# A change to a kernel

A Trainium2 kernel in raw Bass. Each change is traced through the code before it is run; then its result is given, and at the end why.

## The inputs

The reference program's inputs, by name, type and shape:

~~~text
L0_attn_x: float32 [4, 4096, 512]
L0_attn_Wq: float32 [512, 512]
L0_attn_bq: float32 [512]
L0_attn_Wk: float32 [512, 512]
L0_attn_bk: float32 [512]
L0_attn_Wv: float32 [512, 512]
L0_attn_bv: float32 [512]
L0_attn_Wo: float32 [512, 512]
L0_attn_bo: float32 [512]
L0_ffn_weight: float32 [512, 512]
L0_ffn_bias: float32 [512]
~~~

## The kernel

This version passes the check below.

~~~python
from contextlib import ExitStack
import concourse.bass as bass
from concourse import mybir
F32 = mybir.dt.float32
F32R = mybir.dt.float32r
FP8 = mybir.dt.float8e4
ALU = mybir.AluOpType
ACT = mybir.ActivationFunctionType
AX_X = mybir.AxisListType.X
P = 128
NSEQ, LEN, D = 4, 4096, 512
HEADS, DH = 16, 32
G = D // P
HPG = P // DH
TILES = LEN // P
ROWS = NSEQ * P
BLOCK = 32
NBLK = D // BLOCK
FP6_MAX = 7.5
MX_EPS = 1e-30
DEN_EPS = 1e-6
LN_EPS = 1e-5
FP8_SHIFT = 64.0
WORK0, WORK1, DEN, ATT = range(4)
BANK_ORDER = [
    (("k", 0), WORK0), (("o", 3), WORK1), (("xd", 0), ATT), (("k", 1), WORK0), (("k", 2), WORK1),
    (("f", 0), WORK0), (("k", 3), WORK1), (("q", 0), WORK0), (("xd", 1), ATT), (("q", 1), WORK1),
    (("q", 2), WORK0), (("xd", 2), ATT), (("q", 3), WORK1), (("den", 0), DEN), (("f", 1), WORK0),
    (("xd", 3), ATT), (("f", 2), WORK1), (("kn", 0), ATT), (("f", 3), WORK0),
    (("bc", 0), WORK1), (("bc", 1), ATT), (("v", 0), DEN), (("bc", 2), WORK1), (("bc", 3), ATT),
    (("x", 0), WORK0), (("kn", 1), WORK1), (("att", 0), ATT), (("st", 0), WORK0),
    (("v", 1), DEN), (("x", 1), WORK1), (("o", 0), WORK0), (("att", 1), ATT), (("st", 1), WORK1),
    (("kn", 2), WORK0), (("v", 2), DEN), (("x", 2), WORK1), (("o", 1), WORK0), (("att", 2), ATT), (("st", 2), WORK1),
    (("kn", 3), WORK0), (("v", 3), DEN), (("x", 3), WORK1), (("o", 2), WORK0), (("att", 3), ATT), (("st", 3), WORK1),
]
BANK_OF = dict(BANK_ORDER)
STAGES = [stage for stage, _ in BANK_ORDER]
HALVES = 2
HROWS = ROWS // HALVES
SEL_END = (HALVES - 1) * 32 + (G - 1) * HPG
def tile_of(stage):
    name, n = stage
    if name in ("xd", "f") or stage == ("o", 3):
        return -1
    return 1 if name == "x" else 0
def count(tile, n, per=4):
    return tile * per + n + 1
def build(nc, x, wq, wk, wv, wo, wf, bq, bk, bv, bo, bf, consts, out):
    ctx = ExitStack()
    with ctx:
        def sb(name, shape, dt=F32):
            return ctx.enter_context(nc.sbuf_tensor(name, shape, dt))
        def sem(name):
            return ctx.enter_context(nc.semaphore(name))
        w_hi = {m: sb(f"w{m}_hi", [P, G, D], F32R) for m in "qkvof"}
        w_lo = {m: sb(f"w{m}_lo", [P, G, D], F32R) for m in "qkvof"}
        bias_q = sb("bias_q", [P, G])
        bias_k = sb("bias_k", [P, G])
        minus_bias_q = sb("minus_bias_q", [P, G])
        minus_bias_k = sb("minus_bias_k", [P, G])
        bias_v = sb("bias_v", [P, D])
        bias_o = sb("bias_o", [P, D])
        bias_f = sb("bias_f", [P, D])
        ident = sb("ident", [P, P])
        causal = sb("causal", [P, P])
        den_sel = sb("den_sel", [P, SEL_END + P], F32R)
        bc_sel = sb("bc_sel", [P, G, HALVES, P], F32R)
        minus_half = sb("minus_half", [P, 1])
        x_in = sb("x_in", [P, 2, D])
        xn = sb("xn", [P, D])
        xT_hi = sb("xT_hi", [P, G, ROWS], F32R)
        xT_lo = sb("xT_lo", [P, G, ROWS], F32R)
        exp_t = sb("exp_t", [P, 2, ROWS])
        KT = sb("KT", [P, G, ROWS])
        QT = sb("QT", [P, G, ROWS])
        V = sb("V", [P, NSEQ, D])
        kc = sb("kc", [P, G, ROWS])
        carry = sb("carry", [P, G, NSEQ])
        kcq_hi = sb("kcq_hi", [P, 2, ROWS], F32R)
        kcq_lo = sb("kcq_lo", [P, 2, ROWS], F32R)
        rden = sb("rden", [P, HROWS], F32R)
        Kn = sb("Kn", [P, D])
        A = sb("A", [P, HPG, G, P])
        S = sb("S", [P, NSEQ, G, P])
        oT_hi = sb("oT_hi", [P, G, P], F32R)
        oT_lo = sb("oT_lo", [P, G, P], F32R)
        x_res = sb("x_res", [P, NSEQ, D])
        o_buf = sb("o_buf", [P, 2, D])
        q8 = sb("q8", [P, NSEQ, D], FP8)
        amax = sb("amax", [P, NSEQ, NBLK])
        xs = sb("xs", [P, NSEQ, NBLK])
        rxs = sb("rxs", [P, NSEQ, NBLK])
        xd = sb("xd", [P, D])
        xdT_hi1 = sb("xdT_hi1", [P, G, P], F32R)
        xdT_lo1 = sb("xdT_lo1", [P, G, P], F32R)
        xdT_hi = [oT_hi[:], xdT_hi1[:]]
        xdT_lo = [oT_lo[:], xdT_lo1[:]]
        f_buf = sb("f_buf", [P, 2, D])
        F_PLACE = [0, 1, 0, 2]
        f_out = [f_buf[:, 0, :], f_buf[:, 1, :], f_buf[:, 0, :], xd[:]]
        norms = ("x", "o", "r", "f")
        bn = {n: sb(f"bn_{n}", [P, NSEQ, 6]) for n in norms}
        mv = {n: sb(f"mv_{n}", [P, NSEQ, 2]) for n in norms}
        ve = {n: sb(f"ve_{n}", [P, NSEQ]) for n in norms}
        rs = {n: sb(f"rs_{n}", [P, NSEQ]) for n in norms}
        shift = {n: sb(f"shift_{n}", [P, NSEQ]) for n in norms}
        w_amax = sb("w_amax", [P, G * NBLK])
        work = [ctx.enter_context(nc.psum_tensor(f"work{n}", [P, D], F32)) for n in range(2)]
        den_bank = ctx.enter_context(nc.psum_tensor("den_bank", [P, ROWS], F32))
        att_bank_flat = ctx.enter_context(nc.psum_tensor("att_bank", [P, D], F32))
        att_bank = att_bank_flat[:].rearrange("p (g t) -> p g t", g=G)
        score_bank = [ctx.enter_context(nc.psum_tensor(f"score{j}", [P, G, P], F32)) for j in range(HPG)]
        loaded = sem("loaded")
        x_in_loaded = [sem(f"x_in_loaded{n}") for n in range(2)]
        x_res_loaded = [sem(f"x_res_loaded{n}") for n in range(NSEQ)]
        f_place_free = [sem(f"f_place_free{n}") for n in range(3)]
        half_set = sem("half_set")
        w8_set = sem("w8_set")
        passed = sem("passed")
        set_act = sem("set_act")
        set_dve = sem("set_dve")
        set_pe = sem("set_pe")
        x_tr = sem("x_tr")
        k_mm = sem("k_mm")
        q_mm = sem("q_mm")
        v_mm = sem("v_mm")
        den_mm = sem("den_mm")
        bc_mm = sem("bc_mm")
        kn_tr = sem("kn_tr")
        score_mm = sem("score_mm")
        att_mm = sem("att_mm")
        st_mm = sem("st_mm")
        o_mm = sem("o_mm")
        xd_tr = sem("xd_tr")
        f_mm = sem("f_mm")
        xT_hi_set = sem("xT_hi_set")
        k_clamped = sem("k_clamped")
        q_clamped = sem("q_clamped")
        k_act = sem("k_act")
        q_act = sem("q_act")
        exp_done = {m: sem(f"exp_done_{m}") for m in "kq"}
        kcq_hi_set = sem("kcq_hi_set")
        kn_set = sem("kn_set")
        oT_hi_set = sem("oT_hi_set")
        xdT_hi_set = sem("xdT_hi_set")
        seen = {n: sem(f"seen_{n}") for n in norms}
        joined = {n: sem(f"joined_{n}") for n in norms}
        var_set = {n: sem(f"var_set_{n}") for n in norms}
        xn_set = sem("xn_set")
        xT_set = sem("xT_set")
        k_set = sem("k_set")
        scanned = sem("scanned")
        kc_set = sem("kc_set")
        q_set = sem("q_set")
        v_set = sem("v_set")
        den_clamped = sem("den_clamped")
        den_inverted = sem("den_inverted")
        rden_rounded = sem("rden_rounded")
        rden_set = sem("rden_set")
        qn_set = sem("qn_set")
        a_set = sem("a_set")
        oT_set = sem("oT_set")
        s_set = sem("s_set")
        o_biased = sem("o_biased")
        o_normed = sem("o_normed")
        r_normed = sem("r_normed")
        amax_set = sem("amax_set")
        xs_set = sem("xs_set")
        rxs_set = sem("rxs_set")
        q8_set = sem("q8_set")
        xdT_set = sem("xdT_set")
        f_biased = sem("f_biased")
        f_normed = sem("f_normed")
        rs_set = {n: sem(f"rs_set_{n}") for n in norms}
        rstd_set = {n: sem(f"rstd_set_{n}") for n in norms}
        kcq_set = sem("kcq_set")
        kcq_lo_set = sem("kcq_lo_set")
        r_set = sem("r_set")
        xd_set = sem("xd_set")
        out_set = sem("out_set")
        STAGE = {"k": KT, "q": QT, "v": V, "o": kc}
        W_DRAM = {"k": wk, "q": wq, "v": wv, "o": wo}
        N_SETUP = 4 + 1 + 2 + 3 + 2 + 2
        freed = {"x": (xT_set, 4), "k": (k_act, 4), "q": (q_act, 4), "v": (v_set, 4), "bc": (qn_set, 4),
                 "kn": (kn_set, 4), "st": (s_set, 4), "o": (o_biased, 4), "xd": (xdT_set, 4),
                 "f": (f_biased, 4), "att": (oT_set, 4), "den": (den_clamped, 1)}
        def wait_apart(engine, semaphore, value):
            engine.wait_ge(semaphore, value)
            engine.sem_inc(passed, 1)
        def bank(stage):
            return [work[0], work[1], den_bank, att_bank_flat][BANK_OF[stage]]
        def had_before(stage, here, before):
            at = STAGES.index(stage)
            for back in range(1, at + len(STAGES) + 1):
                turns, other = (at - back) // len(STAGES), STAGES[(at - back) % len(STAGES)]
                if BANK_OF[other] == BANK_OF[stage] and tile_of(other) in (before if turns else here):
                    return other, turns
            return None
        block = ctx.enter_context(nc.Block())
        @block.sync
        def _(sp):
            for s in f_place_free:
                sp.sem_inc(s, 16)
            for m in "kqvo":
                sp.dma_start(STAGE[m][:], W_DRAM[m]).then_inc(loaded, 16)
            sp.dma_start(A[:].rearrange("p j g t -> p (j g t)"), wf).then_inc(loaded, 16)
            sp.dma_start(bias_q[:], bq).then_inc(loaded, 16)
            sp.dma_start(bias_k[:], bk).then_inc(loaded, 16)
            for dst, src in ((bias_v, bv), (bias_o, bo), (bias_f, bf)):
                sp.dma_start(dst[:], src.to_broadcast([P, D])).then_inc(loaded, 16)
            sp.dma_start(ident[:], consts[:, 0:P]).then_inc(loaded, 16)
            sp.dma_start(causal[:], consts[:, P:2 * P]).then_inc(loaded, 16)
            sp.dma_start(xd[:, 0:SEL_END + P], consts[:, 2 * P:2 * P + SEL_END + P]).then_inc(loaded, 16)
            sp.dma_start(exp_t[:].rearrange("p u r -> p (u r)"),
                         consts[:, 3 * P + SEL_END:3 * P + SEL_END + HALVES * D]).then_inc(loaded, 16)
            def load_x(tile, b):
                slot = b % 2
                if b >= 2:
                    sp.wait_ge(xn_set, count(tile, b - 2))
                elif not (isinstance(tile, int) and tile == 0):
                    sp.wait_ge(xn_set, count(tile - 1, b + 2))
                sp.dma_start(x_in[:, slot, :], x[b, bass.ts(tile, P), :]).then_inc(x_in_loaded[slot], 16)
            def load_res(tile, b):
                if not (isinstance(tile, int) and tile == 0):
                    sp.wait_ge(out_set, count(tile - 1, b))
                sp.dma_start(x_res[:, b, :], x[b, bass.ts(tile, P), :]).then_inc(x_res_loaded[b], 16)
            def store(tile, b):
                sp.wait_ge(out_set, count(tile, b))
                sp.dma_start(out[b, bass.ts(tile, P), :], f_out[b]).then_inc(f_place_free[F_PLACE[b]], 16)
            def turn(i, prev, cur, nxt):
                if nxt:
                    load_x(i + 1, 0)
                    load_x(i + 1, 1)
                for b in range(NSEQ):
                    if prev:
                        store(i - 1, b)
                    if cur:
                        load_res(i, b)
                    if nxt and b >= 2:
                        load_x(i + 1, b)
            for b in range(NSEQ):
                load_x(0, b)
            turn(0, False, True, True)
            with sp.Fori(1, TILES - 1) as i:
                turn(i, True, True, True)
            turn(TILES - 1, True, True, False)
            turn(TILES, True, False, False)
            for place, s in enumerate(f_place_free):
                sp.wait_ge(s, 16 * (1 + F_PLACE.count(place) * TILES))
        @block.tensor
        def _(pe):
            pe.wait_ge(set_dve, 4)
            for g in range(G):
                if g >= 2:
                    pe.wait_ge(set_dve, 4 + g - 1)
                for c in range(G):
                    last = nc.tensor.transpose(work[g % 2][:, c * P:(c + 1) * P],
                                               A[:, c, g, :], ident[:])
                last.then_inc(set_pe, 1)
            pe.wait_ge(set_dve, 9)
            pe.wait_ge(set_act, 1)
            def take(i, stage, here, before):
                found = had_before(stage, here, before)
                if found is None:
                    return
                other, turns = found
                reader, per = freed[other[0]]
                pe.wait_ge(reader, count(i + turns + tile_of(other), other[1], per))
            def product3(dst, st_hi, st_lo, mv_hi, mv_lo, groups=range(G)):
                for c in groups:
                    nc.tensor.matmul(dst, st_hi(c), mv_hi(c), start=(c == 0), stop=False)
                    nc.tensor.matmul(dst, st_hi(c), mv_lo(c), start=False, stop=False)
                    last = nc.tensor.matmul(dst, st_lo(c), mv_hi(c), start=False, stop=(c == G - 1))
                return last
            def by_feature(m, g):
                cols = slice(g * P, (g + 1) * P)
                return product3(bank((m, g))[:], lambda c: w_hi[m][:, c, cols], lambda c: w_lo[m][:, c, cols],
                                lambda c: xT_hi[:, c, :], lambda c: xT_lo[:, c, :])
            def by_row(m, b, hi, lo, cols, groups=range(G)):
                return product3(bank((m, b))[:], lambda c: hi[:, c, cols], lambda c: lo[:, c, cols],
                                lambda c: w_hi[m][:, c, :], lambda c: w_lo[m][:, c, :], groups)
            def transposes(stage, src):
                for g in range(G):
                    last = nc.tensor.transpose(bank(stage)[:, g * P:(g + 1) * P], src(g), ident[:])
                return last
            def turn(i, here, before):
                prev, cur, nxt = -1 in here, 0 in here, 1 in here
                def k(g):
                    if cur:
                        take(i, ("k", g), here, before)
                        if g == 0:
                            pe.wait_ge(xT_set, count(i, 3))
                        by_feature("k", g).then_inc(k_mm, 1)
                def q(g):
                    if cur:
                        take(i, ("q", g), here, before)
                        by_feature("q", g).then_inc(q_mm, 1)
                def v(b, c):
                    if cur:
                        if c == 0:
                            take(i, ("v", b), here, before)
                        last = by_row("v", b, xT_hi, xT_lo, slice(b * P, (b + 1) * P), [c])
                        if c == G - 1:
                            last.then_inc(v_mm, 1)
                def den(g):
                    if cur:
                        if g == 0:
                            take(i, ("den", 0), here, before)
                        pe.wait_ge(kcq_lo_set, count(i, g))
                        for u in range(HALVES):
                            window = SEL_END - 32 * u - HPG * g
                            sel = den_sel[:, window:window + P]
                            half = slice(u * HROWS, (u + 1) * HROWS)
                            nc.tensor.matmul(den_bank[:, 0:HROWS], sel, kcq_hi[:, g % 2, half],
                                             start=(g == 0 and u == 0), stop=False)
                            last = nc.tensor.matmul(den_bank[:, 0:HROWS], sel, kcq_lo[:, g % 2, half],
                                                    start=False, stop=(g == G - 1 and u == HALVES - 1))
                        last.then_inc(den_mm, 1)
                def bc(g):
                    if cur:
                        take(i, ("bc", g), here, before)
                        if g == 0:
                            pe.wait_ge(rden_set, count(i, 0, 1))
                        for u in range(HALVES):
                            last = nc.tensor.matmul(bank(("bc", g))[:, u * HROWS:(u + 1) * HROWS],
                                                    bc_sel[:, g, u, :], rden[:], start=True, stop=True)
                        last.then_inc(bc_mm, 1)
                def scores(b, g):
                    if cur:
                        cols = slice(b * P, (b + 1) * P)
                        if b == 0:
                            pe.wait_ge(qn_set, count(i, g))
                        for j in range(HPG):
                            rows = slice(j * DH, (j + 1) * DH)
                            if g == 0 and (b > 0 or not isinstance(i, int) or i > 0):
                                pe.wait_ge(a_set, count(i, b * HPG + j, 16) - HPG)
                            last = nc.tensor.matmul(score_bank[j][:, g, :], KT[rows, g, cols], QT[rows, g, cols],
                                                    start=True, stop=True)
                            if g == G - 1:
                                last.then_inc(score_mm, 1)
                def kn(b):
                    if cur:
                        take(i, ("kn", b), here, before)
                        transposes(("kn", b), lambda g: KT[:, g, b * P:(b + 1) * P]).then_inc(kn_tr, 1)
                def attend(b):
                    if cur:
                        pe.wait_ge(a_set, count(i, b * HPG + HPG - 1, 16))
                        pe.wait_ge(v_set, count(i, b))
                        if not isinstance(i, int) or i > 0:
                            pe.wait_ge(s_set, count(i - 1, b))
                        take(i, ("att", b), here, before)
                        for g in range(G):
                            nc.tensor.matmul(att_bank[:, g, :], S[:, b, g, :], QT[:, g, b * P:(b + 1) * P],
                                             start=True, stop=False, skip_group_check=True)
                            for j in range(HPG):
                                feats = slice((g * HPG + j) * DH, (g * HPG + j + 1) * DH)
                                last = nc.tensor.matmul(att_bank[j * DH:(j + 1) * DH, g, :], V[:, b, feats],
                                                        A[:, j, g, :], start=False, stop=True,
                                                        skip_group_check=True)
                        last.then_inc(att_mm, 1)
                def state(b):
                    if cur:
                        take(i, ("st", b), here, before)
                        pe.wait_ge(kn_set, count(i, b))
                        for g in range(G):
                            for j in range(HPG):
                                feats = slice((g * HPG + j) * DH, (g * HPG + j + 1) * DH)
                                last = nc.tensor.matmul(bank(("st", b))[j * DH:(j + 1) * DH, g * DH:(g + 1) * DH],
                                                        Kn[:, feats], V[:, b, feats], start=True, stop=True)
                        last.then_inc(st_mm, 1)
                def x_transposes(b):
                    if nxt:
                        take(i, ("x", b), here, before)
                        pe.wait_ge(xn_set, count(i + 1, b))
                        transposes(("x", b), lambda g: xn[:, g * P:(g + 1) * P]).then_inc(x_tr, 1)
                def o(tile, b):
                    take(i, ("o", b), here, before)
                    pe.wait_ge(oT_set, count(tile, b))
                    by_row("o", b, oT_hi, oT_lo, slice(0, P)).then_inc(o_mm, 1)
                def xd_transposes(b):
                    if prev:
                        take(i, ("xd", b), here, before)
                        pe.wait_ge(xd_set, count(i - 1, b))
                        transposes(("xd", b), lambda g: xd[:, g * P:(g + 1) * P]).then_inc(xd_tr, 1)
                def f(b):
                    if prev:
                        take(i, ("f", b), here, before)
                        pe.wait_ge(xdT_set, count(i - 1, b))
                        by_row("f", b, xdT_hi[b % 2], xdT_lo[b % 2], slice(0, P)).then_inc(f_mm, 1)
                k(0)
                if prev:
                    o(i - 1, 3)
                xd_transposes(0)
                k(1)
                k(2)
                f(0)
                k(3)
                q(0)
                xd_transposes(1)
                q(1)
                q(2)
                xd_transposes(2)
                q(3)
                den(0)
                f(1)
                xd_transposes(3)
                den(1)
                f(2)
                den(2)
                den(3)
                kn(0)
                f(3)
                bc(0)
                bc(1)
                v(0, 0)
                v(0, 1)
                bc(2)
                bc(3)
                scores(0, 0)
                scores(0, 1)
                v(0, 2)
                scores(0, 2)
                scores(0, 3)
                v(0, 3)
                x_transposes(0)
                kn(1)
                attend(0)
                state(0)
                for b in range(1, NSEQ):
                    if b > 1:
                        kn(b)
                    for g in range(G):
                        scores(b, g)
                        v(b, g)
                    x_transposes(b)
                    if cur:
                        o(i, b - 1)
                    attend(b)
                    state(b)
            for b in range(NSEQ):
                found = had_before(("x", b), {1}, set())
                if found:
                    pe.wait_ge(xT_set, count(0, found[0][1]))
                pe.wait_ge(xn_set, count(0, b))
                transposes(("x", b), lambda g: xn[:, g * P:(g + 1) * P]).then_inc(x_tr, 1)
            turn(0, {0, 1}, {1})
            with pe.Fori(1, TILES - 1) as i:
                turn(i, {-1, 0, 1}, {-1, 0, 1})
            turn(TILES - 1, {-1, 0}, {-1, 0, 1})
            turn(TILES, {-1}, {-1, 0})
        @block.scalar
        def _(act):
            act.wait_ge(loaded, 16 * N_SETUP)
            for m in "kqvo":
                nc.scalar.copy(w_hi[m][:], STAGE[m][:])
            nc.scalar.copy(den_sel[:], xd[:, 0:SEL_END + P])
            nc.scalar.copy(bc_sel[:].rearrange("p g u c -> p (g u c)"),
                           exp_t[:].rearrange("p u r -> p (u r)")).then_inc(set_act, 1)
            for g in range(G):
                act.wait_ge(set_pe, g + 1)
                nc.scalar.copy(w_hi["f"][:, g, :], work[g % 2][:]).then_inc(set_act, 1)
            def x_hi(tile, b):
                act.wait_ge(x_tr, count(tile, b))
                nc.scalar.copy(xT_hi[:, :, b * P:(b + 1) * P],
                               bank(("x", b))[:].rearrange("p (g t) -> p g t", g=G)).then_inc(xT_hi_set, 1)
            def norm(tile, n, b, dst, src):
                act.wait_ge(rstd_set[n], count(tile, b))
                return nc.scalar.activation(dst, src, ACT.Identity, bias=shift[n][:, b:b + 1],
                                            scale=rs[n][:, b:b + 1])
            def x_norm(tile, b):
                if b > 0:
                    act.wait_ge(x_tr, count(tile, b - 1))
                elif not (isinstance(tile, int) and tile == 0):
                    act.wait_ge(x_tr, count(tile - 1, 3))
                norm(tile, "x", b, xn[:], x_in[:, b % 2, :]).then_inc(xn_set, 1)
            def feature_map(i, m, g, dst, mm, clamped, done, added):
                bias, minus_bias = {"q": (bias_q, minus_bias_q), "k": (bias_k, minus_bias_k)}[m]
                act.wait_ge(mm, count(i, g))
                if added is not None:
                    act.wait_ge(*added)
                nc.scalar.activation(exp_t[:, g % 2, :], bank((m, g))[:], ACT.Relu, bias=minus_bias[:, g:g + 1],
                                     scale=-1.0).then_inc(clamped, 1)
                nc.scalar.activation(dst[:, g, :], bank((m, g))[:], ACT.Relu, bias=bias[:, g:g + 1]).then_inc(done, 1)
                act.wait_ge(clamped, count(i, g))
                nc.scalar.activation(exp_t[:, g % 2, :], exp_t[:, g % 2, :], ACT.Exp,
                                     scale=-1.0).then_inc(exp_done[m], 1)
            def turn(i, prev, cur, nxt):
                def k(g):
                    if cur:
                        if g >= 2:
                            added = (k_set, count(i, g - 2))
                        elif isinstance(i, int) and i == 0:
                            added = None
                        else:
                            added = (q_set, count(i - 1, g + 2))
                        feature_map(i, "k", g, KT, k_mm, k_clamped, k_act, added)
                def q(g):
                    if cur:
                        added = (q_set, count(i, g - 2)) if g >= 2 else (k_set, count(i, g + 2))
                        feature_map(i, "q", g, QT, q_mm, q_clamped, q_act, added)
                def kcq_high(g):
                    if cur:
                        act.wait_ge(kcq_set, count(i, g))
                        if g >= 2:
                            act.wait_ge(den_mm, count(i, g - 2))
                        nc.scalar.copy(kcq_hi[:, g % 2, :], kc[:, g, :]).then_inc(kcq_hi_set, 1)
                def kn(b):
                    if cur:
                        act.wait_ge(kn_tr, count(i, b))
                        if b == 1:
                            act.wait_ge(st_mm, count(i, 0))
                        nc.scalar.copy(Kn[:], bank(("kn", b))[:]).then_inc(kn_set, 1)
                def o_hi(b):
                    if cur:
                        act.wait_ge(att_mm, count(i, b))
                        nc.scalar.copy(oT_hi[:], att_bank).then_inc(oT_hi_set, 1)
                def o_norm(tile, b):
                    norm(tile, "o", b, o_buf[:, b % 2, :], o_buf[:, b % 2, :]).then_inc(o_normed, 1)
                def r_norm(tile, b):
                    norm(tile, "r", b, o_buf[:, b % 2, :], x_res[:, b, :]).then_inc(r_normed, 1)
                def xd_hi(b):
                    if prev:
                        act.wait_ge(xd_tr, count(i - 1, b))
                        nc.scalar.copy(xdT_hi[b % 2], bank(("xd", b))[:].rearrange("p (g t) -> p g t", g=G)
                                       ).then_inc(xdT_hi_set, 1)
                def f_norm(b):
                    if prev:
                        norm(i - 1, "f", b, f_out[b], f_out[b]).then_inc(f_normed, 1)
                k(0)
                xd_hi(0)
                if prev:
                    r_norm(i - 1, 2)
                k(1)
                if prev:
                    o_norm(i - 1, 3)
                k(2)
                k(3)
                f_norm(0)
                if prev:
                    r_norm(i - 1, 3)
                q(0)
                xd_hi(1)
                q(1)
                kcq_high(0)
                q(2)
                kcq_high(1)
                xd_hi(2)
                q(3)
                kcq_high(2)
                xd_hi(3)
                kcq_high(3)
                f_norm(1)
                kn(0)
                if nxt:
                    x_norm(i + 1, 0)
                f_norm(2)
                if nxt:
                    x_hi(i + 1, 0)
                o_hi(0)
                f_norm(3)
                for b in range(1, NSEQ):
                    kn(b)
                    if nxt:
                        x_norm(i + 1, b)
                    if cur and b >= 2:
                        r_norm(i, b - 2)
                    if nxt:
                        x_hi(i + 1, b)
                    o_hi(b)
                    if cur:
                        o_norm(i, b - 1)
            for b in range(NSEQ):
                x_norm(0, b)
                x_hi(0, b)
            turn(0, False, True, True)
            with act.Fori(1, TILES - 1) as i:
                turn(i, True, True, True)
            turn(TILES - 1, True, True, False)
            turn(TILES, True, False, False)
        @block.vector
        def _(dve):
            nc.vector.memset(S[:], 0.0)
            nc.vector.memset(carry[:], 0.0)
            dve.wait_ge(loaded, 16 * N_SETUP)
            nc.vector.tensor_scalar(minus_bias_q[:], bias_q[:], -1.0, None, ALU.mult)
            nc.vector.tensor_scalar(minus_bias_k[:], bias_k[:], -1.0, None, ALU.mult)
            wf_blocks = A[:].rearrange("p j g t -> p (j g t)").rearrange("p (n k) -> p n k", k=BLOCK)
            w8 = q8[:].rearrange("p b d -> p (b d)").rearrange("p (n k) -> p n k", k=BLOCK)
            wide = [P, G * NBLK, BLOCK]
            nc.vector.tensor_reduce(w_amax[:], wf_blocks, AX_X, ALU.max, apply_absolute_value=True).then_inc(set_dve, 1)
            dve.wait_ge(set_dve, 1)
            ws = xs[:].rearrange("p b n -> p (b n)")
            rws = rxs[:].rearrange("p b n -> p (b n)")
            nc.vector.tensor_scalar(ws, w_amax[:], FP8_SHIFT / FP6_MAX, FP8_SHIFT * MX_EPS,
                                    ALU.mult, ALU.max).then_inc(set_dve, 1)
            dve.wait_ge(set_dve, 2)
            nc.vector.reciprocal(rws, ws).then_inc(set_dve, 1)
            dve.wait_ge(set_dve, 3)
            nc.vector.tensor_tensor(w8, wf_blocks, rws.unsqueeze(2).to_broadcast(wide), ALU.mult,
                                    saturate=False).then_inc(w8_set, 1)
            dve.wait_ge(w8_set, 1)
            nc.vector.tensor_tensor(wf_blocks, w8, ws.unsqueeze(2).to_broadcast(wide), ALU.mult).then_inc(set_dve, 1)
            for g in range(G):
                dve.wait_ge(set_act, 2 + g)
                nc.vector.tensor_tensor(w_lo["f"][:, g, :], work[g % 2][:], w_hi["f"][:, g, :].bitcast(F32),
                                        ALU.subtract).then_inc(set_dve, 1)
            for m in "kqvo":
                last = nc.vector.tensor_tensor(w_lo[m][:], STAGE[m][:], w_hi[m][:].bitcast(F32), ALU.subtract)
            last.then_inc(set_dve, 1)
            def stats(tile, n, b, src):
                nc.vector.bn_stats(bn[n][:, b, :], src).then_inc(seen[n], 1)
                wait_apart(dve, seen[n], count(tile, b))
                nc.vector.bn_aggr(mv[n][:, b, :], bn[n][:, b, :]).then_inc(joined[n], 1)
                dve.wait_ge(joined[n], count(tile, b))
                nc.vector.tensor_scalar(ve[n][:, b:b + 1], mv[n][:, b, 1:2], LN_EPS, None,
                                        ALU.add).then_inc(var_set[n], 1)
            def x_stats(tile, b):
                dve.wait_ge(x_in_loaded[b % 2], 16 * count(tile, b // 2, 2))
                stats(tile, "x", b, x_in[:, b % 2, :])
            def x_lo(tile, b):
                dve.wait_ge(xT_hi_set, count(tile, b))
                cols = slice(b * P, (b + 1) * P)
                nc.vector.tensor_tensor(xT_lo[:, :, cols], bank(("x", b))[:].rearrange("p (g t) -> p g t", g=G),
                                        xT_hi[:, :, cols].bitcast(F32), ALU.subtract).then_inc(xT_set, 1)
            def turn(i, prev, cur, nxt):
                def phi(g, dst, m, done):
                    if cur:
                        dve.wait_ge(exp_done[m], count(i, g))
                        nc.vector.tensor_tensor(dst[:, g, :], exp_t[:, g % 2, :], dst[:, g, :],
                                                ALU.add).then_inc(done, 1)
                def scan(g):
                    if cur:
                        dve.wait_ge(k_set, count(i, g))
                        if isinstance(i, int) and i == 0 and g == 0:
                            dve.wait_ge(set_dve, 9)
                        for b in range(NSEQ):
                            cols = slice(b * P, (b + 1) * P)
                            last = nc.vector.tensor_tensor_scan(kc[:, g, cols], KT[:, g, cols], KT[:, g, cols],
                                                                carry[:, g, b:b + 1], ALU.add, ALU.bypass)
                            last.then_inc(scanned, 1)
                        dve.wait_ge(scanned, count(i, g * NSEQ + 3, 16))
                        nc.vector.tensor_copy(carry[:, g, :], kc[:, g, :].rearrange("p (b t) -> p b t", b=NSEQ)
                                              [:, :, P - 1]).then_inc(kc_set, 1)
                def v_bias(b):
                    if cur:
                        dve.wait_ge(v_mm, count(i, b))
                        nc.vector.tensor_tensor(V[:, b, :], bank(("v", b))[:], bias_v[:], ALU.add).then_inc(v_set, 1)
                def invert():
                    if cur:
                        dve.wait_ge(den_mm, count(i, 3))
                        d = kc[:, 0, 0:HROWS]
                        r = kc[:, 1, 0:HROWS]
                        nc.vector.tensor_scalar(d, den_bank[:, 0:HROWS], DEN_EPS, None, ALU.max).then_inc(den_clamped, 1)
                        dve.wait_ge(den_clamped, count(i, 0, 1))
                        nc.vector.reciprocal(r, d).then_inc(den_inverted, 1)
                        dve.wait_ge(den_inverted, count(i, 0, 1))
                        nc.vector.tensor_copy(rden[:], r).then_inc(rden_rounded, 1)
                        dve.wait_ge(rden_rounded, count(i, 0, 1))
                        nc.vector.tensor_tensor(rden[64:128, :], kc[64:128, 1, 0:HROWS], rden[64:128, :].bitcast(F32),
                                                ALU.subtract).then_inc(rden_set, 1)
                def divide(g):
                    if cur:
                        dve.wait_ge(bc_mm, count(i, g))
                        nc.vector.tensor_tensor(QT[:, g, :], bank(("bc", g))[:], QT[:, g, :],
                                                ALU.mult).then_inc(qn_set, 1)
                def mask(b):
                    if cur:
                        for j in range(HPG):
                            dve.wait_ge(score_mm, count(i, b * HPG + j, 16))
                            nc.vector.tensor_tensor(A[:, j, :, :], score_bank[j][:],
                                                    causal[:].unsqueeze(1).to_broadcast([P, G, P]),
                                                    ALU.mult).then_inc(a_set, 1)
                def o_lo(b):
                    if cur:
                        dve.wait_ge(oT_hi_set, count(i, b))
                        nc.vector.tensor_tensor(oT_lo[:], att_bank, oT_hi[:].bitcast(F32),
                                                ALU.subtract).then_inc(oT_set, 1)
                def add_state(b):
                    if cur:
                        dve.wait_ge(st_mm, count(i, b))
                        for j in range(HPG):
                            rows = slice(j * DH, (j + 1) * DH)
                            last = nc.vector.tensor_tensor(
                                S[rows, b, :, rows], bank(("st", b))[rows, 0:P].rearrange("p (g e) -> p g e", g=G),
                                S[rows, b, :, rows], ALU.add)
                        last.then_inc(s_set, 1)
                def o_bias(tile, b):
                    dve.wait_ge(o_mm, count(tile, b))
                    nc.vector.tensor_tensor(o_buf[:, b % 2, :], bank(("o", b))[:], bias_o[:],
                                            ALU.add).then_inc(o_biased, 1)
                    dve.wait_ge(o_biased, count(tile, b))
                    stats(tile, "o", b, o_buf[:, b % 2, :])
                def r_stats(tile, b):
                    dve.wait_ge(r_set, count(tile, b))
                    stats(tile, "r", b, x_res[:, b, :])
                def quantise(tile, b):
                    z = o_buf[:, b % 2, :]
                    zb = z.rearrange("p (n k) -> p n k", k=BLOCK)
                    dve.wait_ge(r_normed, count(tile, b))
                    nc.vector.tensor_reduce(amax[:, b, :], zb, AX_X, ALU.max,
                                            apply_absolute_value=True).then_inc(amax_set, 1)
                    dve.wait_ge(amax_set, count(tile, b))
                    nc.vector.tensor_scalar(xs[:, b, :], amax[:, b, :], FP8_SHIFT / FP6_MAX, FP8_SHIFT * MX_EPS,
                                            ALU.mult, ALU.max).then_inc(xs_set, 1)
                    dve.wait_ge(xs_set, count(tile, b))
                    nc.vector.reciprocal(rxs[:, b, :], xs[:, b, :]).then_inc(rxs_set, 1)
                    wait_apart(dve, rxs_set, count(tile, b))
                    nc.vector.tensor_tensor(q8[:, b, :].rearrange("p (n k) -> p n k", k=BLOCK), zb,
                                            rxs[:, b, :].unsqueeze(2).to_broadcast([P, NBLK, BLOCK]),
                                            ALU.mult, saturate=False).then_inc(q8_set, 1)
                def xd_lo(b):
                    if prev:
                        dve.wait_ge(xdT_hi_set, count(i - 1, b))
                        nc.vector.tensor_tensor(xdT_lo[b % 2], bank(("xd", b))[:].rearrange("p (g t) -> p g t", g=G),
                                                xdT_hi[b % 2].bitcast(F32), ALU.subtract).then_inc(xdT_set, 1)
                def f_bias(b):
                    if prev:
                        dve.wait_ge(f_mm, count(i - 1, b))
                        if b < 3:
                            stores = (i - 1) * F_PLACE.count(F_PLACE[b]) + b // 2
                            dve.wait_ge(f_place_free[F_PLACE[b]], 16 * (1 + stores))
                        nc.vector.tensor_tensor(f_out[b], bank(("f", b))[:], bias_f[:], ALU.add).then_inc(f_biased, 1)
                def f_stats(b):
                    if prev:
                        dve.wait_ge(f_biased, count(i - 1, b))
                        stats(i - 1, "f", b, f_out[b])
                phi(0, KT, "k", k_set)
                if prev:
                    o_bias(i - 1, 3)
                xd_lo(0)
                phi(1, KT, "k", k_set)
                if prev:
                    quantise(i - 1, 2)
                scan(0)
                phi(2, KT, "k", k_set)
                f_bias(0)
                f_stats(0)
                if prev:
                    r_stats(i - 1, 3)
                scan(1)
                phi(3, KT, "k", k_set)
                scan(2)
                phi(0, QT, "q", q_set)
                if prev:
                    quantise(i - 1, 3)
                xd_lo(1)
                scan(3)
                phi(1, QT, "q", q_set)
                if nxt:
                    x_stats(i + 1, 0)
                phi(2, QT, "q", q_set)
                xd_lo(2)
                phi(3, QT, "q", q_set)
                f_bias(1)
                xd_lo(3)
                f_stats(1)
                f_bias(2)
                invert()
                divide(0)
                divide(1)
                f_stats(2)
                divide(2)
                divide(3)
                f_bias(3)
                for b in range(NSEQ):
                    mask(b)
                    v_bias(b)
                    if nxt:
                        x_lo(i + 1, b)
                    if b == 0:
                        f_stats(3)
                    if cur and b >= 1:
                        o_bias(i, b - 1)
                    if cur and b >= 2:
                        quantise(i, b - 2)
                    o_lo(b)
                    add_state(b)
                    if nxt and b < 3:
                        x_stats(i + 1, b + 1)
                    if cur and b >= 1:
                        r_stats(i, b - 1)
            for b in range(NSEQ):
                x_stats(0, b)
                x_lo(0, b)
            turn(0, False, True, True)
            with dve.Fori(1, TILES - 1) as i:
                turn(i, True, True, True)
            turn(TILES - 1, True, True, False)
            turn(TILES, True, False, False)
        @block.gpsimd
        def _(pool):
            nc.gpsimd.memset(minus_half[:], -0.5).then_inc(half_set, 1)
            pool.wait_ge(half_set, 1)
            def rstd(tile, n, b):
                pool.wait_ge(var_set[n], count(tile, b))
                nc.gpsimd.tensor_tensor(rs[n][:, b:b + 1], ve[n][:, b:b + 1], minus_half[:],
                                        ALU.pow).then_inc(rs_set[n], 1)
                wait_apart(pool, rs_set[n], count(tile, b))
                nc.gpsimd.tensor_scalar(shift[n][:, b:b + 1], mv[n][:, b, 0:1], rs[n][:, b:b + 1], -1.0,
                                        ALU.mult, ALU.mult).then_inc(rstd_set[n], 1)
            def turn(i, prev, cur, nxt):
                def residual(tile, b):
                    pool.wait_ge(x_res_loaded[b], 16 * count(tile, 0, 1))
                    pool.wait_ge(o_normed, count(tile, b))
                    nc.gpsimd.tensor_tensor(x_res[:, b, :], x_res[:, b, :], o_buf[:, b % 2, :],
                                            ALU.add).then_inc(r_set, 1)
                def dequantise(b):
                    if prev:
                        if b > 0:
                            pool.wait_ge(xd_tr, count(i - 1, b - 1))
                        else:
                            pool.wait_ge(f_place_free[2], 16 * i)
                        wait_apart(pool, q8_set, count(i - 1, b))
                        nc.gpsimd.tensor_tensor(xd[:].rearrange("p (n k) -> p n k", k=BLOCK),
                                                q8[:, b, :].rearrange("p (n k) -> p n k", k=BLOCK),
                                                xs[:, b, :].unsqueeze(2).to_broadcast([P, NBLK, BLOCK]),
                                                ALU.mult).then_inc(xd_set, 1)
                def output(b):
                    if prev:
                        pool.wait_ge(f_normed, count(i - 1, b))
                        nc.gpsimd.tensor_tensor(f_out[b], f_out[b], x_res[:, b, :],
                                                ALU.add).then_inc(out_set, 1)
                def kcq(g):
                    if cur:
                        pool.wait_ge(kc_set, count(i, g))
                        pool.wait_ge(q_set, count(i, g))
                        nc.gpsimd.tensor_tensor(kc[:, g, :], kc[:, g, :], QT[:, g, :], ALU.mult).then_inc(kcq_set, 1)
                def kcq_low(g):
                    if cur:
                        pool.wait_ge(kcq_hi_set, count(i, g))
                        nc.gpsimd.tensor_tensor(kcq_lo[:, g % 2, :], kc[:, g, :], kcq_hi[:, g % 2, :].bitcast(F32),
                                                ALU.subtract).then_inc(kcq_lo_set, 1)
                dequantise(0)
                if prev:
                    rstd(i - 1, "r", 2)
                dequantise(1)
                if prev:
                    rstd(i - 1, "o", 3)
                    residual(i - 1, 3)
                    rstd(i - 1, "r", 3)
                    rstd(i - 1, "f", 0)
                    output(0)
                dequantise(2)
                kcq(0)
                kcq_low(0)
                kcq(1)
                kcq_low(1)
                dequantise(3)
                kcq(2)
                kcq_low(2)
                kcq(3)
                kcq_low(3)
                if prev:
                    rstd(i - 1, "f", 1)
                if nxt:
                    rstd(i + 1, "x", 0)
                output(1)
                if prev:
                    rstd(i - 1, "f", 2)
                output(2)
                if prev:
                    rstd(i - 1, "f", 3)
                output(3)
                for b in range(1, NSEQ):
                    if nxt:
                        rstd(i + 1, "x", b)
                    if cur and b >= 2:
                        rstd(i, "r", b - 2)
                    if cur:
                        rstd(i, "o", b - 1)
                        residual(i, b - 1)
            for b in range(NSEQ):
                rstd(0, "x", b)
            turn(0, False, True, True)
            with pool.Fori(1, TILES - 1) as i:
                turn(i, True, True, True)
            turn(TILES - 1, True, True, False)
            turn(TILES, True, False, False)
def shape_constants(np):
    ident = np.eye(P, dtype=np.float32)
    causal = np.triu(np.ones((P, P), np.float32))
    gather = np.zeros((P, SEL_END + P), np.float32)
    spread = np.zeros((P, G, HALVES, P), np.float32)
    for p in range(P):
        for part in (0, 64):
            gather[p, SEL_END + part + p // DH] = 1.0
            for g in range(G):
                for u in range(HALVES):
                    spread[part + 32 * u + g * HPG + p // DH, g, u, p] = 1.0
    return np.concatenate([ident, causal, gather, spread.reshape(P, -1)], axis=1)
def kernel(L0_attn_x, L0_attn_Wq, L0_attn_bq, L0_attn_Wk, L0_attn_bk, L0_attn_Wv, L0_attn_bv,
           L0_attn_Wo, L0_attn_bo, L0_ffn_weight, L0_ffn_bias):
    import numpy as np
    import concourse.bacc as bacc
    from concourse.bass_utils import run_bass_kernel_spmd
    def input_major(w):
        return np.ascontiguousarray(np.asarray(w).T.reshape(G, P, D).transpose(1, 0, 2))
    def row(v):
        return np.asarray(v).reshape(1, D)
    def by_group(v):
        return np.ascontiguousarray(np.asarray(v).reshape(G, P).T)
    arrays = {
        "x": np.ascontiguousarray(L0_attn_x),
        "wq": input_major(L0_attn_Wq), "wk": input_major(L0_attn_Wk),
        "wv": input_major(L0_attn_Wv), "wo": input_major(L0_attn_Wo),
        "wf": np.ascontiguousarray(np.asarray(L0_ffn_weight).reshape(G, P, D).transpose(1, 0, 2).reshape(P, G * D)),
        "bq": by_group(L0_attn_bq), "bk": by_group(L0_attn_bk),
        "bv": row(L0_attn_bv), "bo": row(L0_attn_bo), "bf": row(L0_ffn_bias),
        "consts": shape_constants(np),
    }
    nc = bacc.Bacc("TRN2", target_bir_lowering=False, num_devices=1)
    args = [nc.dram_tensor(f"in_{n}", a.shape, F32, kind="ExternalInput").ap() for n, a in arrays.items()]
    out = nc.dram_tensor("out", (NSEQ, LEN, D), F32, kind="ExternalOutput").ap()
    build(nc, *args, out)
    r = run_bass_kernel_spmd(nc, [{f"in_{n}": a for n, a in arrays.items()}], core_ids=[0])
    return r.results[0]["out"]
~~~

## The check

Each version is built for the chip and then run in the instruction-level simulator with its race detector on. The run must end, and the outputs must be finite and agree with the reference within bounds. A version can fail by a data race, a semaphore race, a deadlock, NaN or inf, wrong values, a read of memory that it has not written, or a refusal by the build. The simulator fills memory that was never written with NaN and refuses most reads of bytes that still belong to an earlier tile. The race detector takes semaphore waits and drains, with what follows from them, as order. Queue order serves between TensorE's matmuls and transposes, except in the row-tile case below; on another engine it does not order a compute instruction's write after an earlier compute instruction's read, whatever the distance. It also counts as data races, when nothing orders them, two engines on one PSUM bank and 32-partition quadrant, reads included; two matmuls from different row tiles of one tiling mode into one bank and quadrant; and two Pool instructions in which different Q7 cores both read or both write the same 16 partitions, the cores being counted from each operand's start partition. A wait on an engine's compute instruction covers its earlier compute instructions. Most reads of SBUF or PSUM bytes last written under another tensor's name are refused, padding included.

## Change 1, to the kernel above

~~~diff
--- before.py
+++ after.py
@@ -196,6 +196,16 @@
                 if BANK_OF[other] == BANK_OF[stage] and tile_of(other) in (before if turns else here):
                     return other, turns
             return None
+        def kcq(i, cur, engine, ops, g):
+            if cur:
+                engine.wait_ge(kc_set, count(i, g))
+                engine.wait_ge(q_set, count(i, g))
+                ops.tensor_tensor(kc[:, g, :], kc[:, g, :], QT[:, g, :], ALU.mult).then_inc(kcq_set, 1)
+        def kcq_low(i, cur, engine, ops, g):
+            if cur:
+                engine.wait_ge(kcq_hi_set, count(i, g))
+                ops.tensor_tensor(kcq_lo[:, g % 2, :], kc[:, g, :], kcq_hi[:, g % 2, :].bitcast(F32),
+                                  ALU.subtract).then_inc(kcq_lo_set, 1)
         block = ctx.enter_context(nc.Block())
         @block.sync
         def _(sp):
@@ -535,10 +545,10 @@
                     o_norm(i - 1, 3)
                 k(2)
                 k(3)
+                q(0)
                 f_norm(0)
                 if prev:
                     r_norm(i - 1, 3)
-                q(0)
                 xd_hi(1)
                 q(1)
                 kcq_high(0)
@@ -547,8 +557,8 @@
                 xd_hi(2)
                 q(3)
                 kcq_high(2)
+                kcq_high(3)
                 xd_hi(3)
-                kcq_high(3)
                 f_norm(1)
                 kn(0)
                 if nxt:
@@ -740,18 +750,20 @@
                 scan(1)
                 phi(3, KT, "k", k_set)
                 scan(2)
+                scan(3)
                 phi(0, QT, "q", q_set)
-                if prev:
-                    quantise(i - 1, 3)
                 xd_lo(1)
-                scan(3)
-                phi(1, QT, "q", q_set)
                 if nxt:
                     x_stats(i + 1, 0)
+                phi(1, QT, "q", q_set)
+                if prev:
+                    quantise(i - 1, 3)
                 phi(2, QT, "q", q_set)
                 xd_lo(2)
                 phi(3, QT, "q", q_set)
+                kcq(i, cur, dve, nc.vector, 3)
                 f_bias(1)
+                kcq_low(i, cur, dve, nc.vector, 3)
                 xd_lo(3)
                 f_stats(1)
                 f_bias(2)
@@ -820,16 +832,6 @@
                         pool.wait_ge(f_normed, count(i - 1, b))
                         nc.gpsimd.tensor_tensor(f_out[b], f_out[b], x_res[:, b, :],
                                                 ALU.add).then_inc(out_set, 1)
-                def kcq(g):
-                    if cur:
-                        pool.wait_ge(kc_set, count(i, g))
-                        pool.wait_ge(q_set, count(i, g))
-                        nc.gpsimd.tensor_tensor(kc[:, g, :], kc[:, g, :], QT[:, g, :], ALU.mult).then_inc(kcq_set, 1)
-                def kcq_low(g):
-                    if cur:
-                        pool.wait_ge(kcq_hi_set, count(i, g))
-                        nc.gpsimd.tensor_tensor(kcq_lo[:, g % 2, :], kc[:, g, :], kcq_hi[:, g % 2, :].bitcast(F32),
-                                                ALU.subtract).then_inc(kcq_lo_set, 1)
                 dequantise(0)
                 if prev:
                     rstd(i - 1, "r", 2)
@@ -837,19 +839,17 @@
                 if prev:
                     rstd(i - 1, "o", 3)
                     residual(i - 1, 3)
+                    rstd(i - 1, "f", 0)
                     rstd(i - 1, "r", 3)
-                    rstd(i - 1, "f", 0)
                     output(0)
                 dequantise(2)
-                kcq(0)
-                kcq_low(0)
-                kcq(1)
-                kcq_low(1)
+                kcq(i, cur, pool, nc.gpsimd, 0)
+                kcq_low(i, cur, pool, nc.gpsimd, 0)
+                kcq(i, cur, pool, nc.gpsimd, 1)
+                kcq_low(i, cur, pool, nc.gpsimd, 1)
+                kcq(i, cur, pool, nc.gpsimd, 2)
+                kcq_low(i, cur, pool, nc.gpsimd, 2)
                 dequantise(3)
-                kcq(2)
-                kcq_low(2)
-                kcq(3)
-                kcq_low(3)
                 if prev:
                     rstd(i - 1, "f", 1)
                 if nxt:
~~~

### Trace

1. The diff, hunk by hunk.
 - Shared helpers `kcq` and `kcq_low` move to the outer scope and take an engine. They touch `kc`, `QT`, `kcq_hi`, `kcq_lo`, and semaphores `kcq_set`, `kcq_lo_set`.
 - ACT: `q(0)` goes before `f_norm(0)` and `r_norm(i - 1, 3)`.
 - ACT: `kcq_high(3)` goes before `xd_hi(3)`.
 - DVE: `scan(3)` goes before `phi(0, QT...)`; `x_stats(i + 1, 0)` goes before `phi(1, QT...)`; `quantise(i - 1, 3)` follows it. `kcq(...,3)` and `kcq_low(...,3)` are added around `f_bias(1)`.
 - Pool: the local helpers go; `rstd f 0` goes before `rstd r 3`; kcq 0, 1, 2 run before `dequantise(3)`; group 3 is gone from Pool.

2. Operands of the new DVE instructions. `kc[:, 3, :]` times `QT[:, 3, :]` is [128, 512] F32 in SBUF, and both operands start at partition 0. `kcq_lo[:, 1, :]` is written as F32R from `kc` and a bitcast of `kcq_hi`. DVE already makes the same kind of write into `xT_lo`. No size, dtype or memory changes, and no allocation is added.

3. Do the reorderings make a cycle? In a middle turn, ACT `q(0)` needs `q_mm`, for which PE `take` needs `f_biased` of f 0. DVE `f_bias(0)` comes before `phi(0, QT)`, so that is met. `q(0)` also waits `k_set` at 4i+3, set by `phi(2, KT)`, which is earlier too. ACT `f_norm(0)` needs Pool `rstd f 0`, whose `f_stats(0)` comes before `r_stats(3)` on DVE, matching the new Pool order.
 - `quantise(i - 1, 3)` waits `r_normed`, issued on ACT before `q(1)`, while `phi(1, QT)` waits for `q(1)`. This agrees with the new DVE order.
 - `kcq_low(3)` on DVE waits `kcq_hi_set` at 4i+4. ACT `kcq_high(3)` waits `den_mm` at 4i+2. PE reaches den(1) through f(1) and xd_transposes(3). f(1) needs `xd_lo(1)`, earlier on DVE. xd_transposes(3) needs `xdT_set` of `xd_lo(2)`, also earlier, and Pool `dequantise(3)`, which follows kcq_low(2).
 - kcq_low(2) needs kcq_high(2), which needs `den_mm` at 4i+1 and no later DVE work. `f_bias(1)` before `kcq_low(3)` needs f(1), issued after den(0).
 - `kcq_high(3)` no longer waits behind `xd_hi(3)`, and PE den(1) does not need that. No cycle appears.

4. Buffer reuse with group 3 on DVE. `scan(3)` of turn i+1 overwrites `kc[:, 3, :]`, last read by ACT `kcq_high(3)` and DVE `kcq_low(3)` in turn i. `invert` waits `den_mm` at 4i+4, and PE den(3) waits `kcq_lo_set` at 4i+4. That value takes all four increments of the turn, so both reads are closed. `divide(3)` writes `QT[:, 3, :]` after `bc_mm`, itself after that chain. `kcq_lo` slot 1 is rewritten after `kcq_high(3)` has seen den(1) done. These close.

5. Who increments `kcq_set` now? In the original, Pool alone did, in order of g, so value 4i+3 meant group 2 was finished. Now Pool supplies groups 0, 1, 2 and DVE supplies group 3. ACT `kcq_high(g)` runs `act.wait_ge(kcq_set, count(i, g))`. At i = 0 the waits are 1, 2, 3, 4; at i = 5 they are 21, 22, 23, 24; at i = 31 they are 125 to 128.
 - Question: can DVE's group-3 increment arrive before Pool's group-2 increment, so that ACT's wait for 3 passes on the wrong one?

6. What must precede DVE `kcq(3)` at i = 0: `kc_set` at 4, from `scan(3)`, and `q_set` at 4, from `phi(3, QT)`. The latter waits `exp_done["q"]` at 4, from ACT `q(3)`. ACT's queue before q(3) holds `kcq_high(0)`, q(2), `kcq_high(1)` and `xd_hi(2)`. So `kcq_set` at 2 is guaranteed by then: Pool groups 0 and 1 are done. `kcq_high(2)`, the wait for 3, comes after q(3) on ACT and cannot hold it back.
 - ACT `q(3)` also waits `q_mm` at 4 and `q_set` at 2. PE before q(3) has only xd_transposes(2), which in a middle turn waits for Pool `dequantise(2)`, ahead of kcq(0). den(0) follows q(3) on PE. DVE's `xd_lo(2)` waits for ACT `xd_hi(2)`, which says no more.
 - Pool `kcq(2)` sits behind `kcq_low(1)`, which waits `kcq_hi_set` at 2, then needs `kc_set` at 3 and `q_set` at 3. DVE supplies those, but nothing on DVE waits for Pool's result.
 - So after `kcq_high(1)` Pool has two tensor instructions to do, while ACT and DVE go through q(3), phi(3) and kcq(3) independently. Both increments, Pool's group 2 and DVE's group 3, are free to be the third. The Trainium skill's architecture page says engines run in parallel and synchronise only through semaphores; no wait orders this pair.

7. Consequence: the wait `kcq_set >= 3` can be met by DVE's increment, and ACT would then copy `kc[:, 2, :]` while Pool has yet to multiply it. The structure is the same in every turn with `cur`, including i = 0, where `prev` work is absent.

8. `kcq_lo_set` has the same shape. PE den(2) waits for 4i+3; Pool `kcq_low(2)` and DVE `kcq_low(3)` both follow ACT copies. DVE needs `kcq_hi_set` at 4i+4, Pool only 4i+3, and nothing makes DVE wait for Pool. Either increment can be the third. `passed` also has increments from two engines, but no wait uses it.

9. Pool's own sequence: `rstd f 0` before `rstd r 3` touches separate columns, each under its own `var_set`. `dequantise(3)` after kcq_low(2) waits `xd_tr` and `q8_set`, and xd_transposes(3) depends on it. That is harmless.

10. Weighing: steps 3 and 4 close deadlock and buffer reuse. Steps 5 to 8 leave two semaphores, each with waits that increments from two unordered engines can meet, from the first turn on. A semaphore ambiguity is present whatever the timing; the data race on `kc[:, 2, :]` follows from it. The forecast is a report of a semaphore race on `kcq_set`, met at `kcq_high(2)` of turn 0.

Verdict before the run: it fails with a semaphore race (chance of passing: 4 in 100).

### Result

The version failed with a semaphore race.

~~~text
SemaphoreRace: Activation (I-2267) waits for semaphore $185 kcq_set >= 3, which can be met by Pool (I-3724) (incremented it to 3) and also by DVE (I-2734) (incremented it to 4): on hardware the wait may pass after either.
~~~

## Trying a fix

Steps 5 to 7 found it: on `kcq_set`, Pool's I-3724 (to 3) and DVE's I-2734 (to 4) both meet Activation's wait. Step 8 names the twin, `kcq_lo_set`. Each engine needs its own semaphore and count, which leaves DVE's group 3 independent of Pool.

~~~diff
--- before.py
+++ after.py
@@ -174,6 +174,6 @@
         rs_set = {n: sem(f"rs_set_{n}") for n in norms}
         rstd_set = {n: sem(f"rstd_set_{n}") for n in norms}
-        kcq_set = sem("kcq_set")
-        kcq_lo_set = sem("kcq_lo_set")
+        kcq_set = [sem(f"kcq_set{n}") for n in range(2)]
+        kcq_lo_set = [sem(f"kcq_lo_set{n}") for n in range(2)]
         r_set = sem("r_set")
         xd_set = sem("xd_set")
@@ -201,10 +201,10 @@
                 engine.wait_ge(kc_set, count(i, g))
                 engine.wait_ge(q_set, count(i, g))
-                ops.tensor_tensor(kc[:, g, :], kc[:, g, :], QT[:, g, :], ALU.mult).then_inc(kcq_set, 1)
+                ops.tensor_tensor(kc[:, g, :], kc[:, g, :], QT[:, g, :], ALU.mult).then_inc(kcq_set[g // 3], 1)
         def kcq_low(i, cur, engine, ops, g):
             if cur:
                 engine.wait_ge(kcq_hi_set, count(i, g))
                 ops.tensor_tensor(kcq_lo[:, g % 2, :], kc[:, g, :], kcq_hi[:, g % 2, :].bitcast(F32),
-                                  ALU.subtract).then_inc(kcq_lo_set, 1)
+                                  ALU.subtract).then_inc(kcq_lo_set[g // 3], 1)
         block = ctx.enter_context(nc.Block())
         @block.sync
@@ -317,5 +317,5 @@
                         if g == 0:
                             take(i, ("den", 0), here, before)
-                        pe.wait_ge(kcq_lo_set, count(i, g))
+                        pe.wait_ge(kcq_lo_set[g // 3], count(i, g % 3, 1 if g == 3 else 3))
                         for u in range(HALVES):
                             window = SEL_END - 32 * u - HPG * g
@@ -511,5 +511,5 @@
                 def kcq_high(g):
                     if cur:
-                        act.wait_ge(kcq_set, count(i, g))
+                        act.wait_ge(kcq_set[g // 3], count(i, g % 3, 1 if g == 3 else 3))
                         if g >= 2:
                             act.wait_ge(den_mm, count(i, g - 2))
~~~

Each semaphore now has one incrementing engine. Pool's pair reaches 3i+1 to 3i+3 for groups 0 to 2, and DVE's pair reaches i+1 for group 3. PE still waits for all four low parts before den(3) ends, so buffer reuse stays closed. Two more semaphores are needed, and kcq_set had number 185 of 256, so they should fit. The remaining risk is a fault in the reorderings that the first report hid; none appears in the waits. Chance of passing: 90 in 100.

The patched version passed the check.

The pass confirms the split (not run on a chip), and it bears out the reorderings together, not singly. It cures the fault and gives up only two semaphores. The cause's "Each engine needs its own semaphore" is too strong: a DVE wait for Pool's group 2 before each of its increments would also order them. "independent of Pool" is too broad: DVE's `kcq` for group 3 still comes, through ACT's `kcq_high(1)` and `q(3)`, after Pool's `kcq` for groups 0 and 1 and is free only of group 2, and DVE's `kcq_low` for group 3 follows `kcq_high(2)` through ACT.

## Why change 1 failed

An increment that a wait did not count is harmless if it is ordered after that wait or after the increments counted; the message rests on that rule, and the group-3 increment met neither condition. Before the change Pool alone incremented, in order of g, which protected these lines. A chip would be harmed: ACT could copy `kc[:, 2, :]` before Pool's product has landed (not run).

The trace in hindsight. Steps 5 and 6 decided it, and the result bears out the named wait.

Step 6 has two slips. For i = 0 it says the ACT queue before q(3) "holds `kcq_high(0)`, q(2), `kcq_high(1)` and `xd_hi(2)`"; `xd_hi` is under `if prev`, so turn 0 has no such instruction. It also says "PE before q(3) has only xd_transposes(2)"; the PE queue also holds `k(0)` to `k(3)`, `q(0)` to `q(2)`, and in a middle turn `o(i - 1, 3)`, `f(0)` and two earlier `xd_transposes`. Neither alters the finding.

Step 8's second race, on `kcq_lo_set`, follows from the code only in turn 0, and was not reported; the patched version removes it. In later turns step 8's "nothing makes DVE wait for Pool" is false, and so is step 10's "from the first turn on" for this semaphore: DVE's `kcq_low(3)` waits for ACT's `kcq_high(3)`, which waits for PE's den(1), which follows `xd_transposes(3)`, which waits for Pool's `dequantise(3)`, issued after Pool's `kcq_low(2)`. Step 3 had traced that chain. The patched version's pass also supports step 3 on the reordering.

To carry over. When part of a loop's work moves to another engine but keeps incrementing the same counted semaphore, check for each wait on it that every increment which the wait does not count is ordered after that wait, or after the increments that it counts.
